# A change to a kernel

A Trainium2 kernel in raw Bass. Each change is traced through the code before it is run; then its result is given, and at the end why.

## The inputs

From the reference program:

~~~python
kernel_name = 'mk_macaron_d2_jaxref_r8_ef87c6'
~~~

The reference program's inputs, by name, type and shape:

~~~text
L0_attn_x: float32 [16, 256, 128]
L0_attn_qkv_weight: float32 [384, 128]
L0_attn_proj_weight: float32 [128, 128]
L0_attn_proj_bias: float32 [128]
L0_ffn_k0: bool [256, 512]
L0_ffn_k1: bool [512, 512]
L0_ffn_k2: bool [512, 128]
L0_ffn_s0: float32 []
L0_ffn_s1: float32 []
L0_ffn_s2: float32 []
L1_attn_past_states: float32 [2, 1, 256, 128]
L1_attn_Wq: float32 [128, 128]
L1_attn_bq: float32 [128]
L1_attn_Wk: float32 [128, 128]
L1_attn_bk: float32 [128]
L1_attn_Wv: float32 [128, 128]
L1_attn_bv: float32 [128]
L1_attn_Wo: float32 [128, 128]
L1_attn_bo: float32 [128]
L1_attn_Wrq: float32 [128, 128]
L1_attn_brq: float32 [128]
L1_attn_Wrk: float32 [128, 128]
L1_attn_brk: float32 [128]
L1_attn_Wrv: float32 [128, 128]
L1_attn_brv: float32 [128]
L1_attn_Wg: float32 [256, 128]
L1_attn_bg: float32 [128]
L1_ffn_Wr: float32 [128, 8]
L1_ffn_br: float32 [8]
L1_ffn_W1: float32 [8, 128, 512]
L1_ffn_b1: float32 [8, 512]
L1_ffn_W2: float32 [8, 512, 128]
L1_ffn_b2: float32 [8, 128]
~~~

## The kernel

This version passes the check below. Parts that the changes do not touch are left out, as marked.

~~~python
from contextlib import ExitStack
import concourse.bass as bass
from concourse import mybir
F32 = mybir.dt.float32
F32R = mybir.dt.float32r
U8 = mybir.dt.uint8
U32 = mybir.dt.uint32
ALU = mybir.AluOpType
ACT = mybir.ActivationFunctionType
AX = mybir.AxisListType
P = 128
BATCH, SEQ, C = 16, 256, 128
# ... lines 13 to 17 left out
HB = 4
LN_EPS = 1e-5
LIN_EPS = 1e-15
NE = 8
NH = 16
D = C // NH
NG = 4
PAST = 2
SCALE = float(1.0 / (D ** 0.5))
BT = SEQ // P
# ... lines 28 to 30 left out
def stats_vector(v, nc, b, s, layer):
# ... lines 32 to 37 left out
    nc.vector.tensor_tensor(diff, even[:, :, 1], odd[:, :, 1], ALU.subtract).then_inc(done, 1)
# ... lines 39 to 65 left out
FFN_XT, FFN_Y, FFN_YT = 4, 5, 6
def ffn_tensor(pe, nc, b, s):
    bank = b.banks
    def turn_x(c):
# ... lines 70 to 72 left out
        for j in range(CT):
            mm = pe.transpose(bank[:, FFN_XT, P * j:P * j + P], b.xn[:, j, :], b.ident[:, :])
        mm.then_inc(s["xt_full"], 1)
    def first(c):
# ... lines 77 to 83 left out
    def middle(c, m):
        for k in range(HB):
# ... lines 86 to 89 left out
            mm = pe.matmul(bank[:, m, :], w, b.h_lo[:, k, :], start=False, stop=k == HB - 1)
        mm.then_inc(s["z_full"], 1)
    def last(c):
        pe.wait_ge(s["y_copied"], c + 1)
        for k in range(HB):
            pe.wait_ge(s["z_split"], 8 * c + 5 + k)
            pe.matmul(bank[:, FFN_Y, :], b.k2[:, k, :], b.g_hi[:, k, :], start=k == 0, stop=False)
            mm = pe.matmul(bank[:, FFN_Y, :], b.k2[:, k, :], b.g_lo[:, k, :], start=False, stop=k == HB - 1)
        mm.then_inc(s["y_full"], 1)
    def turn_y(c):
        pe.wait_ge(s["y_copied"], c + 2)
        pe.wait_ge(s["x_added"], c + 1)
        for j in range(CT):
            mm = pe.transpose(bank[:, FFN_YT, P * j:P * j + P], b.y[:, P * j:P * j + P], b.ident[:, :])
        mm.then_inc(s["yt_full"], 1)
# ... lines 105 to 125 left out
def ffn_scalar(act, nc, b, s):
    bank = b.banks
    stats_scalar(act, nc, b, s)
    act.sem_inc(s["y_copied"], 1)
# ... lines 130 to 158 left out
def ffn_vector(v, nc, b, s, layer):
    bank = b.banks
    stats_vector(v, nc, b, s, layer)
    v.sem_inc(s["x_added"], 1)
# ... lines 163 to 168 left out
    def x_lo(c):
        v.wait_ge(s["x_hi"], c + 1)
        nc.vector.tensor_tensor(b.xl[:, :], bank[:, FFN_XT, :], b.xh[:, :].bitcast(F32),
                                ALU.subtract).then_inc(s["x_split"], 1)
    def relu_lo(n, m, hi, lo):
        v.wait_ge(s["z_hi"], n + 1)
        nc.vector.scalar_tensor_tensor(lo[:, m, :], bank[:, m, :], 0.0, hi[:, m, :].bitcast(F32),
                                       ALU.max, ALU.subtract).then_inc(s["z_split"], 1)
    def add(c):
        v.wait_ge(s["yt_full"], c + 1)
        xs = b.xc[:, bass.ds(c, 1), :]
        nc.vector.tensor_tensor(xs, xs, bank[:, FFN_YT:FFN_YT + 1, :], ALU.add).then_inc(s["x_added"], 1)
        v.wait_ge(s["x_added"], c + 2)
        for j in range(CT):
            nc.vector.bn_stats(b.bn[:, bass.ds(c * CT + j, 1), :], b.x[:, bass.ds(c * CT + j, 1), :]).then_inc(b.bn_done, 1)
# ... lines 184 to 209 left out
LIN_XT, LIN_Q, LIN_KV, LIN_SUM, LIN_NUM = 0, 1, 2, 4, 6
def lin_tensor(pe, nc, b, s):
    bank = b.banks
    with pe.Fori(0, NCH) as c:
        pe.wait_ge(s["xn_ready"], c + 1)
        pe.wait_ge(s["x_added"], c + 1)
        for j in range(CT):
            mm = pe.transpose(bank[:, LIN_XT, P * j:P * j + P], b.xn[:, j, :], b.ident[:, :])
        mm.then_inc(s["xt_full"], 1)
        pe.wait_ge(s["xt_ready"], c + 1)
        for half in range(2):
            for j in range(2):
                t = 2 * half + j
                mm = pe.matmul(bank[:, LIN_KV + half, 256 * j:256 * j + 256], b.xT[:, P * t:P * t + P],
                               b.wkv0[:, :], start=True, stop=True)
            mm.then_inc(s["kv_full"], 1)
        pe.matmul(bank[:, LIN_Q, :], b.wq0[:, :], b.xT[:, :], start=True, stop=True).then_inc(s["q_full"], 1)
        for e in range(2):
            pe.wait_ge(s["kv_ready"], 2 * c + e + 1)
            for j in range(2):
                t = 2 * e + j
                mm = pe.matmul(bank[:, LIN_SUM + e, 0:256], b.kv[:, t, 0:P], b.kv[:, t, P:3 * P],
                               start=j == 0, stop=j == 1)
            mm.then_inc(s["sum_full"], 1)
# ... lines 234 to 240 left out
        for e in range(2):
            pe.wait_ge(s["ratio_ready"], 2 * c + e + 1)
            for j in range(2):
# ... lines 244 to 246 left out
                mm = pe.matmul(bank[:, LIN_XT, P * t:P * t + P], b.ones[0:1, 0:P], b.pb0[0:1, :],
                               start=False, stop=True)
        mm.then_inc(s["y_full"], 1)
def lin_scalar(act, nc, b, s):
    bank = b.banks
# ... lines 252 to 262 left out
def lin_vector(v, nc, b, s, layer):
    bank = b.banks
    stats_vector(v, nc, b, s, layer)
    v.sem_inc(s["x_added"], 1)
# ... lines 267 to 269 left out
    def attend(c):
# ... lines 271 to 274 left out
        for e in range(2):
            v.wait_ge(s["ratio_full"], 2 * c + e + 1)
            sl = slice(SEQ * e, SEQ * e + SEQ)
            nc.vector.tensor_scalar(b.rec[:, sl], bank[:, LIN_NUM + e, SEQ:2 * SEQ], LIN_EPS, None, ALU.add).then_inc(s["den"], 1)
            v.wait_ge(s["den"], 2 * c + e + 1)
            nc.vector.reciprocal(b.rec[:, sl], b.rec[:, sl]).then_inc(s["inv"], 1)
# ... lines 281 to 283 left out
    def add(c):
        v.wait_ge(s["y_full"], c + 1)
        xs = b.xc[:, bass.ds(c, 1), :]
        nc.vector.tensor_tensor(xs, xs, bank[:, LIN_XT:LIN_XT + 1, :], ALU.add).then_inc(s["x_added"], 1)
        v.wait_ge(s["x_added"], c + 2)
        for j in range(CT):
            nc.vector.bn_stats(b.bn[:, bass.ds(c * CT + j, 1), :], b.x[:, bass.ds(c * CT + j, 1), :]).then_inc(b.bn_done, 1)
# ... lines 291 to 303 left out
MOE_XT, MOE_LG = 6, 7
MOE_Y, MOE_YT = (4, 6), (5, 7)
# ... lines 306 to 313 left out
def moe_gpsimd(pool, nc, b, s):
    w2 = b.w2_raw[:, :, :].rearrange("p k c -> p (k c)")
    def split(e, half, part):
# ... lines 317 to 320 left out
        else:
            pool.wait_ge(s["weights_hi"], 2 * e + part - 1)
            nc.gpsimd.tensor_tensor(w_lo, raw, w_hi.bitcast(F32), ALU.subtract).then_inc(s["weights_split"], 1)
    def hi(n):
        pool.wait_ge(s["z_gelu"], HB * n + HI_GPSIMD + 1 + HB)
        pool.wait_ge(s["h_used"], HB * n + HI_GPSIMD + 1)
        pool.sem_inc(s["passed"], 1)
        nc.gpsimd.tensor_copy(b.h_hi[:, HI_GPSIMD, :], b.h_raw[:, HI_GPSIMD, :]).then_inc(s["hi_gpsimd"], 1)
    def expert(e, half):
# ... lines 330 to 332 left out
        pool.sem_inc(s["passed"], 1)
# ... lines 334 to 338 left out
    pool.sem_inc(s["weights_split"], 2)
# ... lines 340 to 348 left out
def moe_tensor(pe, nc, b, s):
    bank = b.banks
    pe.sem_inc(s["h_used"], HB)
    pe.sem_inc(s["lg_full"], 1)
    pe.sem_inc(s["yt_full"], 1)
    with pe.Fori(0, NCH) as c:
        pe.wait_ge(s["xn_ready"], c + 1)
        pe.wait_ge(s["x_split"], c + 1)
        for j in range(CT):
            mm = pe.transpose(bank[:, MOE_XT, P * j:P * j + P], b.xn[:, j, :], b.ident[:, :])
        mm.then_inc(s["xt_full"], 1)
        pe.wait_ge(s["xt_ready"], c + 1)
        pe.wait_ge(s["lg_ready"], c + 1)
        for j in range(CT):
            mm = pe.matmul(bank[:, MOE_LG, NE * j:NE * j + NE], b.xT[:, P * j:P * j + P], b.wr[:, :],
                           start=True, stop=True)
        mm.then_inc(s["lg_full"], 1)
    def first(n, c, m, half):
# ... lines 367 to 381 left out
    def turn_y(n, parity):
        pe.wait_ge(s["y_copied"], n + 1 + 2)
        pe.wait_ge(s["x_added"], n + 1)
        for j in range(CT):
            mm = pe.transpose(bank[:, MOE_YT[parity], P * j:P * j + P], b.y[:, P * j:P * j + P], b.ident[:, :])
        mm.then_inc(s["yt_full"], 1)
    def step(e, c, parity, half, edge=None):
# ... lines 389 to 417 left out
def moe_scalar(act, nc, b, s):
    bank = b.banks
    stats_scalar(act, nc, b, s)
    act.sem_inc(s["z_gelu"], HB)
    act.sem_inc(s["y_copied"], 2)
# ... lines 423 to 429 left out
    def gelu(n, e, m):
        act.wait_ge(s["z_full"], HB * n + m + 1)
        act.wait_ge(s["h_split"], HB * n + m + 1)
        act.sem_inc(s["passed"], 1)
        nc.scalar.activation(b.h_raw[:, m, :], bank[:, m, :], ACT.Gelu,
                             bias=b.b1[:, bass.ds(4 * e + m, 1)]).then_inc(s["z_gelu"], 1)
    def hi(n, m):
        act.wait_ge(s["z_gelu"], HB * n + m + 1 + HB)
        act.wait_ge(s["h_used"], HB * n + m + 1)
        act.sem_inc(s["passed"], 1)
# ... lines 440 to 447 left out
    def y_copy(n, e, parity):
        act.wait_ge(s["h_used"], HB * n + HB + HB)
        act.wait_ge(s["yt_full"], n + 1)
        act.sem_inc(s["passed"], 1)
        nc.scalar.activation(b.y[:, :], bank[:, MOE_Y[parity], :], ACT.Identity,
                             bias=b.b2[:, bass.ds(e, 1)]).then_inc(s["y_copied"], 1)
    def expert(e, last=False):
# ... lines 455 to 468 left out
def moe_vector(v, nc, b, s, layer):
    bank = b.banks
    stats_vector(v, nc, b, s, layer)
    v.sem_inc(s["h_split"], HB)
    v.sem_inc(s["x_added"], 2)
    for name in ("x_split", "lg_ready"):
        v.sem_inc(s[name], 1)
# ... lines 476 to 480 left out
    def route(c):
        v.wait_ge(s["x_hi"], c + 1)
        nc.vector.tensor_tensor(b.xl_all[:, bass.ds(c * CH, CH)], bank[:, MOE_XT, :],
                                b.xh_all[:, bass.ds(c * CH, CH)].bitcast(F32), ALU.subtract).then_inc(s["x_split"], 1)
# ... lines 485 to 488 left out
        v.sem_inc(s["passed"], 1)
# ... lines 490 to 492 left out
        nc.vector.tensor_tensor(diff, b.top[:, :, 1], b.top[:, :, 0], ALU.subtract).then_inc(s["rt_diff"], 1)
# ... lines 494 to 525 left out
    def lo(n, m):
# ... lines 527 to 532 left out
        nc.vector.tensor_tensor(b.h_lo[:, m, :], b.h_raw[:, m, :], b.h_hi[:, m, :].bitcast(F32),
                                ALU.subtract).then_inc(s["h_split"], 1)
    def hi(n):
        v.wait_ge(s["z_gelu"], HB * n + HI_VECTOR + 1 + HB)
        v.wait_ge(s["h_used"], HB * n + HI_VECTOR + 1)
        v.sem_inc(s["passed"], 1)
        nc.vector.tensor_copy(b.h_hi[:, HI_VECTOR, :], b.h_raw[:, HI_VECTOR, :]).then_inc(s["hi_vector"], 1)
    def add(n, e, c, parity):
        v.wait_ge(s["yt_full"], n + 2)
        v.wait_ge(s["x_added"], n + 2)
        for j in range(CT):
            xs = b.x[:, bass.ds(c * CT + j, 1), :]
            ins = nc.vector.scalar_tensor_tensor(xs, bank[:, MOE_YT[parity]:MOE_YT[parity] + 1, P * j:P * j + P],
                                                 b.wfe[:, bass.ds(c * CT * NE + j * NE + e, 1)], xs,
                                                 ALU.mult, ALU.add)
        ins.then_inc(s["x_added"], 1)
    def step(n, e, c, parity):
# ... lines 550 to 572 left out
    step(n, NE - 2, NCH - 1, 1)
    step(n + 1, NE - 1, 0, 0)
    with v.Fori(0, NCH // 2 - 2) as i:
        step(n + 2 * i + 2, NE - 1, 2 * i + 1, 1)
        step(n + 2 * i + 3, NE - 1, 2 * i + 2, 0)
    step(n + NCH - 2, NE - 1, NCH - 3, 1)
    add(NE * NCH - 2, NE - 1, NCH - 2, 0)
    add(NE * NCH - 1, NE - 1, NCH - 1, 1)
    v.wait_ge(s["x_added"], NE * NCH + 2)
    with v.Fori(0, TILES) as t:
# ... lines 583 to 641 stand in the diff
            beside = side[g, (2 * n + u) % per_group]
            yield from beside[0:1]
            if n > 1:
# ... lines 645 to 662 stand in the diff
        self.n = {}
        self.mark = {}
    def add(self, key, k=1):
        self.n[key] = self.n.get(key, 0) + k
    def at(self, key):
# ... lines 668 to 685 stand in the diff
        pass
    elif kind in ("k", "q", "rq"):
        k.add("s")
        k.add("split")
        if kind == "k":
            k.add("masked")
    elif kind == "mix":
# ... lines 693 to 735 stand in the diff
    k = Counts()
    pe.sem_inc(s["pv_done"], P_SLOTS // 2)
    pe.sem_inc(s["flipped"], PV_SLOTS)
    pe.wait_ge(b.loaded["att"], 16 * b.n_loads["att"])
    pe.wait_ge(s["sel_ready"], 2)
    units = []
# ... lines 742 to 748 stand in the diff
        if uses_st:
            pe.wait_ge(s["st_free"], k.at("st") + 1)
            st = ST_BANK + 2 * k.slot("st", ST_SLOTS)
# ... lines 752 to 758 stand in the diff
                elif first:
                    pe.wait_ge(s["s_free"], k.mark["q", 0] + 1 + S_SLOTS)
                    pe.wait_ge(s["masked"], NG * k.at("prep") + NG + 1)
# ... lines 762 to 779 stand in the diff
            for n in range(4):
                h = 4 * g + 2 * (u % 2) + n // 2
                if kind == "own":
                    lhs, rhs = b.k_own[:, h, tiles[n % 2]], b.q_own[:, g, :]
                else:
                    at = SEQ * (u // 2) + P * (n % 2)
                    lhs, rhs = b.k_rec[:, h, at:at + P], b.q_rec[:, g, :]
                mm = pe.matmul(bank[:, st + n // 2, SEQ * (n % 2):SEQ * (n % 2) + SEQ], lhs, rhs,
                               start=True, stop=True)
# ... lines 789 to 806 stand in the diff
                mm = pe.transpose(bank[:, pv_bank, SEQ + P * j:SEQ + P * j + P],
                                  b.pvs[:, k.slot("flip", PV_SLOTS), tiles[j]], b.ident[:, :])
            mm.then_inc(s["flipped"], 1)
            k.mark["flip_" + kind] = k.at("flip")
        elif what == "past" and kind == "k":
            pe.matmul(out_s[0:QK, :], b.wrk[:, g, :], b.pastT[:, :], start=True, stop=True).then_inc(s["s_full"], 1)
        elif what == "past":
            for n in range(PAST * BT):
                out = bank[:, st, P * n:P * n + P]
                pe.matmul(out, b.pastT[:, P * n:P * n + P], b.wrv[:, :], start=True, stop=False)
# ... lines 817 to 823 stand in the diff
            w = {"k": b.wk, "q": b.wq, "rq": b.wrq}[kind]
            rhs = b.outT[:, :] if kind == "rq" else b.xT[:, 0:SEQ]
            pe.matmul(out_s[0:QK, 0:SEQ], w[:, g, :], rhs, start=True, stop=True).then_inc(s["s_full"], 1)
            k.mark[kind, g] = k.at("s")
        elif what == "prep" and kind == "x":
            pe.wait_ge(s["xn_ready"], k.at("prep") + 1)
            for j in range(BT):
                mm = pe.transpose(bank[:, st, tiles[j]], b.xn[:, j, :], b.ident[:, :])
            mm.then_inc(s["st_full"], 1)
            k.mark["xT"] = k.at("st")
        elif what == "prep" and kind == "v":
            for j in range(BT):
                mm = pe.matmul(bank[:, st, tiles[j]], b.xT[:, tiles[j]], b.wv[:, :], start=True, stop=True)
            mm.then_inc(s["st_full"], 1)
        elif what == "own" and kind == "ctx":
            pe.wait_ge(s["normed"], k.mark["flip_own"] + 1 + PV_SLOTS)
# ... lines 840 to 848 stand in the diff
            pe.wait_ge(s["normed"], k.mark["flip_start"] + PV_SLOTS)
            for j in range(BT):
                mm = pe.transpose(bank[:, st, tiles[j]], b.rctx[:, j, :], b.ident[:, :])
# ... lines 852 to 860 stand in the diff
            pe.transpose(out_s[:, 0:P], b.mixd[:, tiles[g]], b.ident[:, :]).then_inc(s["s_full"], 1)
    run_prologue(k, body)
    run_steps(pe, k, body)
def att_scalar(act, nc, b, s):
    bank = b.banks
    stats_scalar(act, nc, b, s)
# ... lines 867 to 873 stand in the diff
            act.wait_ge(s["pv_done"], k.at("save") + 1 + P_SLOTS // 2)
            act.wait_ge(s["flipped"], k.at("save") + 1)
            nc.scalar.copy(b.pvs[:, k.slot("save", PV_SLOTS), :], bank[:, pv_bank, 0:SEQ]).then_inc(s["pv_saved"], 1)
            return
        if kind in ("k", "q", "rq"):
            act.wait_ge(s["s_full"], k.at("s") + 1)
            width = PAST * SEQ if what == "past" else SEQ
            if what == "prep" and kind == "k":
                act.wait_ge(s["masked"], k.at("masked") - NG + 1)
            dst = {"k": b.k_parts, "q": b.q_own, "rq": b.q_rec}[kind]
            bias = b.brk if what == "past" else {"k": b.bk, "q": b.bq, "rq": b.brq}[kind]
            nc.scalar.activation(dst[0:QK, g, 0:width], bank[0:QK, S_BANK + k.slot("s", S_SLOTS), 0:width],
                                 ACT.Identity, bias=bias[0:QK, g:g + 1]).then_inc(s["s_hi"], 1)
            return
# ... lines 888 to 894 stand in the diff
            nc.scalar.activation(b.p[:, k.slot("unit", P_SLOTS), :].rearrange("p (a n) -> p a n", a=2),
                                 bank[:, st:st + 2, :], ACT.Exp, scale=SCALE).then_inc(s["st_free"], 1)
        elif what == "past":
            nc.scalar.copy(b.v_rec[:, :, :, 0:D],
                           bank[:, st, :].rearrange("p (n h d) -> p n h d", h=NH, d=D)).then_inc(s["st_free"], 1)
        elif kind == "v":
            nc.scalar.copy(b.v_own[:, :, :, 0:D],
                           bank[:, st, 0:SEQ].rearrange("p (n h d) -> p n h d", h=NH, d=D)).then_inc(s["st_free"], 1)
        elif kind == "x":
            nc.scalar.copy(b.xT[:, 0:SEQ], bank[:, st, 0:SEQ]).then_inc(s["st_free"], 1)
        elif what == "own" and kind == "ctx":
            nc.scalar.activation(b.ctxT[:, :], bank[:, st, 0:SEQ], ACT.Identity,
                                 bias=b.bv[:, 0:1]).then_inc(s["st_free"], 1)
        elif what == "fin" and kind == "ctx":
            nc.scalar.activation(b.rcT[:, :], bank[:, st, 0:SEQ], ACT.Identity,
                                 scale=1.0 / PAST).then_inc(s["st_free"], 1)
# ... lines 911 to 919 stand in the diff
    act.wait_ge(s["half_bg"], 1)
    run_prologue(k, body)
    run_steps(act, k, body)
def att_gpsimd(pool, nc, b, s):
    pool.wait_ge(b.loaded["att"], 16 * b.n_loads["att"])
# ... lines 925 to 935 stand in the diff
            for h in range(4):
                out = b.k_rec[0:QK, 4 * g + h, :] if what == "past" else b.k_own[0:QK, 4 * g + h, :]
                width = PAST * SEQ if what == "past" else SEQ
                ins = nc.gpsimd.tensor_scalar(out, b.k_parts[0:QK, g, 0:width].bitcast(F32), b.headmask[0:QK, h:h + 1],
                                              1.0, ALU.mult, ALU.mult)
            ins.then_inc(s["masked"], 1)
    run_prologue(k, body)
    run_steps(pool, k, body)
def att_vector(v, nc, b, s, layer):
    bank = b.banks
    stats_vector(v, nc, b, s, layer)
    v.sem_inc(s["s_free"], S_SLOTS)
    v.sem_inc(s["normed"], PV_SLOTS)
    v.wait_ge(b.loaded["att"], 16 * b.n_loads["att"])
    nc.vector.tensor_copy(b.k_rec[QK:P, :, :].rearrange("p h (a n) -> p (h a) n", a=PAST),
                          b.sel[QK:P, NH:NH + NH * PAST, None].to_broadcast([32, NH * PAST, SEQ])).then_inc(s["sel_ready"], 1)
    nc.vector.tensor_scalar(b.bg[:, :], b.bg[:, :], 0.5, None, ALU.mult).then_inc(s["half_bg"], 1)
    k = Counts()
    def xn(entry):
        for j in range(BT):
            ins = normalise(nc, b, b.xn[:, j, :], bass.ds(entry * BT + j, 1))
        ins.then_inc(s["xn_ready"], 1)
    xn(0)
    def body(what, kind, g, u, t, e):
# ... lines 960 to 976 stand in the diff
        elif kind in ("k", "q", "rq"):
            v.wait_ge(s["s_hi"], k.at("split") + 1)
            width = PAST * SEQ if what == "past" else SEQ
            dst = {"k": b.k_parts, "q": b.q_own, "rq": b.q_rec}[kind]
            bias = b.brk if what == "past" else {"k": b.bk, "q": b.bq, "rq": b.brq}[kind]
            rows = slice(32, 64) if kind == "k" else slice(64, 96)
            part = dst[rows, g, 0:width]
            nc.vector.scalar_tensor_tensor(part, src[rows, 0:width], bias[rows, g:g + 1], part.bitcast(F32),
                                           ALU.add, ALU.subtract).then_inc(s["s_free"], 1)
        elif what == "flip":
            n = k.at("flip")
# ... lines 988 to 993 left out
            ctx = b.ctx if kind == "own" else b.rctx
            out = ctx[:, :, 32 * g:32 * g + 32].rearrange("p j (h d) -> p j h d", d=D)
            inv = inv[:, :, :, None].to_broadcast([P, BT, 4, D])
            if kind == "own" or u == 0:
                nc.vector.tensor_tensor(out, acc[:, :, :, 0:D], inv, ALU.mult).then_inc(s["normed"], 1)
            else:
                nc.vector.tensor_tensor(b.rec_tmp[:, :, :, :], acc[:, :, :, 0:D], inv, ALU.mult).then_inc(s["scaled"], 1)
                v.wait_ge(s["scaled"], k.at("scaled") + 1)
                nc.vector.tensor_tensor(out, out, b.rec_tmp[:, :, :, :], ALU.add).then_inc(s["normed"], 1)
        elif what == "fin" and kind == "ctx":
# ... lines 1004 to 1022 stand in the diff
            nc.vector.bn_stats(b.bn[:, bass.ds(tile, 1), :], xs).then_inc(b.bn_done, 1)
    run_prologue(k, body)
    run_steps(v, k, body)
def macaron(nc, a, out):
    with ExitStack() as ctx:
        def sb(name, shape, dt=F32):
            return ctx.enter_context(nc.sbuf_tensor(name, shape, dt))
        def sems(prefix, names):
            return {n: ctx.enter_context(nc.semaphore(f"{prefix}_{n}")) for n in names}
# ... lines 1032 to 1063 left out
        b.wkv0 = sb("wkv0", [P, 2 * C])
        b.wp0 = sb("wp0", [P, C])
        b.pb0 = sb("pb0", [1, C])
        b.blockmask = sb("blockmask", [P, 2 * C])
# ... lines 1068 to 1071 left out
        b.rec, b.ratio, b.qT = (work[:, n * CH:(n + 1) * CH] for n in (4, 5, 6))
# ... lines 1073 to 1091 left out
        b.wg = sb("wg", [P, 2, C])
# ... lines 1093 to 1097 left out
        b.q_own, b.q_rec = (sb(n, [P, NG, SEQ], F32R) for n in ("q_own", "q_rec"))
        b.k_parts = sb("k_parts", [QK, NG, PAST * SEQ], F32R)
        b.m_own, b.m_rec = (sb(n, [P, BT, QK + P], F32R) for n in ("m_own", "m_rec"))
        b.mx_own = sb("mx_own", [P, BT, 4])
        b.mx_rec = sb("mx_rec", [P, BT, 8])
        b.p = work[:, :].rearrange("p (k n) -> p k n", k=P_SLOTS)
        b.v_own = sb("v_own", [P, BT, NH, VW])
        b.v_rec = sb("v_rec", [P, PAST * BT, NH, VW])
        b.pvs = sb("pvs", [P, 2, SEQ])
# ... lines 1107 to 1113 stand in the diff
            "ffn": [(b.k0u[:, :, :], a["L0_ffn_k0"].rearrange("(h p) n -> p h n", p=P)),
                    (b.k1u[:, :, :], a["L0_ffn_k1"].rearrange("(k p) n -> p k n", p=P)),
                    (b.k2u[:, :, :], a["L0_ffn_k2"].rearrange("(k p) n -> p k n", p=P)),
                    (b.sc[:, 0:3], a["s_cols"]), (b.ident[:, :], a["ident"])],
            "lin": [(b.wq0[:, :], a["wqkv0_t"][:, 0:C]), (b.wkv0[:, :], a["wqkv0_t"][:, C:3 * C]),
                    (b.wp0[:, :], a["wproj0_t"]), (b.pb0[:, :], a["L0_attn_proj_bias"].rearrange("(o f) -> o f", o=1)),
                    (b.blockmask[:, :], a["blockmask"])],
# ... lines 1121 to 1136 left out
        x_in = [ctx.enter_context(nc.semaphore(f"x_in{c}")) for c in range(NCH)]
        b.bn_done = ctx.enter_context(nc.semaphore("bn_done"))
        x_out = ctx.enter_context(nc.semaphore("x_out"))
# ... lines 1140 to 1173 left out
        def _(pool):
            nc.gpsimd.memset(b.ones[:, :], 1.0).then_inc(setup["fills"], 1)
            nc.gpsimd.memset(b.kv[:, :, 2 * C:3 * C], 1.0).then_inc(setup["fills"], 1)
            nc.gpsimd.memset(b.v_own[:, :, :, D:D + 1], 1.0).then_inc(setup["fills"], 1)
            nc.gpsimd.memset(b.v_rec[:, :, :, D:D + 1], 1.0).then_inc(setup["fills"], 1)
            nc.gpsimd.memset(b.v_own[:, :, :, D + 1:VW], 0.0).then_inc(setup["fills"], 1)
            nc.gpsimd.memset(b.v_rec[:, :, :, D + 1:VW], 0.0).then_inc(setup["fills"], 1)
            nc.gpsimd.memset(b.m_own[:, :, :].bitcast(F32), 0.0).then_inc(setup["fills"], 1)
            nc.gpsimd.memset(b.m_rec[:, :, :].bitcast(F32), 0.0).then_inc(setup["fills"], 1)
# ... lines 1183 to 1200 left out
        def _(v):
# ... lines 1202 to 1207 left out
            nc.vector.tensor_tensor(sign, pos, neg, ALU.subtract).then_inc(setup["signs"], 1)
# ... lines 1209 to 1212 left out
            nc.vector.tensor_tensor(b.k0f[:, :], b.k0u[:, 0, :], b.k0u[:, 1, :], ALU.subtract).then_inc(setup["diff"], 1)
# ... lines 1214 to 1287 left out
~~~

## The check

Each version is built for the chip and then run in the instruction-level simulator with its race detector on. The run must end, and the outputs must be finite and agree with the reference within bounds. A version can fail by a data race, a semaphore race, a deadlock, NaN or inf, wrong values, a read of memory that it has not written, or a refusal by the build. The simulator fills memory that was never written with NaN and refuses most reads of bytes that still belong to an earlier tile. The race detector takes semaphore waits and drains, with what follows from them, as order. Queue order serves between TensorE's matmuls and transposes, except in the row-tile case below; on another engine it does not order a compute instruction's write after an earlier compute instruction's read, whatever the distance. It also counts as data races, when nothing orders them, two engines on one PSUM bank and 32-partition quadrant, reads included; two matmuls from different row tiles of one tiling mode into one bank and quadrant; and two Pool instructions in which different Q7 cores both read or both write the same 16 partitions, the cores being counted from each operand's start partition. A wait on an engine's compute instruction covers its earlier compute instructions. Most reads of SBUF or PSUM bytes last written under another tensor's name are refused, padding included.

## Change 1, to the kernel above

~~~diff
--- before.py
+++ after.py
@@ -583,59 +583,68 @@
         nc.vector.bn_stats(b.bn[:, bass.ds(t, 1), :], b.x[:, bass.ds(t, 1), :]).then_inc(b.bn_done, 1)
 ATT_SEMS = STATS_SEMS + ["xn_ready", "sel_ready", "s_full", "s_hi", "s_free", "st_full", "st_free", "masked",
                          "shift_hi", "shift_cols", "pv_done", "pv_saved", "flipped", "inv", "scaled", "normed",
-                         "half_bg", "kept", "mix"]
+                         "half_bg", "kept", "kept_older", "mix"]
 S_BANK, ST_BANK, PV_BANK = 0, 2, 6
 QK = 96
 S_SLOTS, ST_SLOTS, PV_SLOTS = 2, 2, 2
 P_SLOTS = 6
 def maxima(kind, g):
-    return [("max", kind, g, h, t) for h in range(4 if kind == "rec" else 2) for t in range(BT)]
-def step_order(own, rec, prep, fin):
+    return [("max", kind, g, h, t) for h in range(4 if kind in ("rec", "rnext") else 2) for t in range(BT)]
+def step_order(own, mid, rec, prep, fin):
     kinds = (["own"] if own else []) + (["rec"] if rec else [])
     if not kinds:
         yield from (("fin", kind, g, 0, 0) for kind, g in (("ctx", 0), ("gate", 0), ("mix", 0), ("mix", 1)))
         return
     pairs = [(kind, g, half) for g in range(NG) for kind in kinds for half in range(PAST if kind == "rec" else 1)]
     per_group = 2 * len(pairs) // NG
+    last_at = per_group - 1
     side = {(g, at): [] for g in range(NG) for at in range(per_group)}
-    start = []
+    tail_turn = []
     for g in range(NG):
-        if own:
-            ahead = maxima("own", g + 1) if g + 1 < NG else maxima("next", 0) if prep else []
-            turn = [("turn", "own", g + 1, 0, 0)] if g + 1 < NG else [("turn", "next", 0, 0, 0)] if prep else []
+        ahead = rec_next = turn = rec_turn = []
+        if own and (g + 1 < NG or prep):
+            name = ("own", g + 1) if g + 1 < NG else ("next", 0)
+            ahead, turn = maxima(*name), [("shift",) + name + (0, 0), ("turn",) + name + (0, 0)]
+        if rec and g + 1 < NG or mid and g + 1 == NG:
+            name = ("rec", g + 1) if g + 1 < NG else ("rnext", 0)
+            rec_next, rec_turn = maxima(*name), [("shift",) + name + (0, 0), ("turn",) + name + (0, 0)]
         if own and rec:
-            rec_now, rec_next = maxima("rec", g), maxima("rec", g + 1) if g + 1 < NG else []
-            side[g, 0] += rec_now[6:8] if g > 0 else rec_now[2:4]
-            side[g, 1] += rec_now[4:8] if g == 0 else []
-            side[g, 1] += ahead[0:1] + [("turn", "rec", g, 0, 0)] + ahead[1:2]
-            side[g, 2] += ahead[2:4]
-            side[g, 3] += rec_next[0:2] + turn
-            side[g, 4] += rec_next[2:4]
-            side[g, 5] += rec_next[4:6]
-            start += rec_now[0:2] if g == 0 else []
+            side[g, 1] += ahead[0:3]
+            side[g, 2] += ahead[3:4] + turn[0:1]
+            side[g, 3] += rec_next[0:2] + turn[1:2] + rec_next[2:3]
+            side[g, 4] += rec_next[3:4]
+            side[g, 5] += rec_next[4:7]
+            if g + 1 < NG:
+                side[g + 1, 0] += rec_next[7:8] + rec_turn[0:1]
+                side[g + 1, 1] += rec_turn[1:2]
         elif own:
-            side[g, 0] += ahead
-            side[g, 1] += turn
+            side[g, 0] += ahead + turn[0:1]
+            side[g, 1] += rec_next[0:1] + turn[1:2] + rec_next[1:7]
         else:
-            ahead = maxima("rec", g + 1) if g + 1 < NG else []
             for at in range(4):
-                side[g, at] += ahead[2 * at:2 * at + 2]
-            side[g, 3] += [("turn", "rec", g + 1, 0, 0)] if ahead else []
-            start += maxima("rec", 0) + [("turn", "rec", 0, 0, 0)] if g == 0 else []
+                side[g, at] += rec_next[2 * at:2 * at + 2]
+            if g + 1 < NG:
+                side[g, 3] += rec_turn
+        if g + 1 == NG and rec_next:
+            tail_turn = [rec_next[7:8] if own else [], rec_turn[0:1], rec_turn[1:2]]
     if fin:
-        start += [("fin", "ctx", 0, 0, 0)]
-        side[0, 0] += [("fin", "gate", 0, 0, 0)]
-        for j in range(BT):
-            side[1, 2 + j] += [("fin", "mix", j, 0, 0)]
-    if rec:
-        side[1, 3] += [("keep", "out", 0, 0, 0)]
+        side[0, 0] += [("fin", "ctx", 0, 0, 0)]
+        side[0, 2] += [("fin", "gate", 0, 0, 0)]
+        side[1, 0] += [("fin", "mix", 0, 0, 0)]
+        side[1, last_at] += [("fin", "mix", 1, 0, 0)]
+    if mid or rec:
+        side[1, last_at] += [("keep", "out", 0, 0, 0)]
     if prep:
         side[0, 0] += [("norm", "x", 0, 0, 0)]
         side[0, 1] += [("prep", "x", 0, 0, 0)]
-        for g in range(NG - 1):
+    for g in range(NG - 1):
+        if prep:
             side[g + 1, 0] += [("prep", "k", g, 0, 0)]
             side[g + 1, 1] += [("prep", "q", g, 0, 0)]
-    yield from start
+        if mid:
+            side[g + 1, min(4, last_at)] += [("mid", "rq", g, 0, 0)]
+    if mid:
+        yield "mid", "out", 0, 0, 0
     for n, (kind, g, half) in enumerate(pairs):
         for u in range(2):
             yield "unit", kind, g, 2 * half + u, 0
@@ -645,18 +654,33 @@
                 yield ("flip" if u else "save",) + pairs[n - 2] + (0,)
             if n > 0 and u:
                 yield ("pv",) + pairs[n - 1] + (0,)
-            yield from beside[1:]
-    before, last = pairs[-2] + (0,), pairs[-1] + (0,)
-    own_last = [("own", "ctx", 0, 0, 0), ("own", "out", 0, 0, 0)] if own else [None, None]
-    early = own_last if rec else [None, None]
-    late = [None, None] if rec else own_last
-    last_k, last_q, v = [(("prep",) + what + (0, 0)) if prep else None
-                         for what in (("k", NG - 1), ("q", NG - 1), ("v", 0))]
-    rq = [("own", "rq", g, 0, 0) if own else None for g in range(NG)]
-    tail = [last_k, early[0], ("save",) + before, ("pv",) + last, early[1], last_q, ("flip",) + before, v,
-            ("save",) + last]
-    tail += rq[0:2] + [("flip",) + last] + rq[2:4] if rec else [("flip",) + last] + late + rq
-    yield from (event for event in tail if event)
+                yield from beside[1:2]
+                yield ("pv",) + pairs[n - 1] + (1,)
+                yield from beside[2:]
+            else:
+                yield from beside[1:]
+    before, last = pairs[-2], pairs[-1]
+    own_ctx = [("own", "ctx", 0, 0, 0)] if own else []
+    last_max, last_shift, last_turn = tail_turn or ([], [], [])
+    last_k, last_q, v = [[("prep",) + what + (0, 0)] if prep else [] for what in (("k", NG - 1), ("q", NG - 1), ("v", 0))]
+    yield from last_max
+    yield from last_shift
+    yield from last_k
+    if rec:
+        yield from own_ctx
+    yield ("save",) + before + (0,)
+    yield ("pv",) + last + (0,)
+    yield from last_turn
+    yield ("pv",) + last + (1,)
+    yield from last_q
+    yield ("flip",) + before + (0,)
+    yield from v
+    yield ("save",) + last + (0,)
+    if mid:
+        yield "mid", "rq", NG - 1, 0, 0
+    yield ("flip",) + last + (0,)
+    if not rec:
+        yield from own_ctx
 class Counts:
     def __init__(self):
         self.base = {}
@@ -668,18 +692,20 @@
         return self.base.get(key, 0) + self.n.get(key, 0)
     def slot(self, key, slots):
         return self.n.get(key, 0) % slots
-def count_event(k, what, kind, u):
+def count_event(k, what, kind, u, t):
     if what == "max":
         k.add("s")
     elif what == "turn":
         k.add("st")
         k.add("turn")
+    elif what == "shift":
+        k.add("shift")
     elif what == "unit":
         k.add("st")
         k.add("unit")
         k.add("unit_pair", u % 2)
     elif what in ("pv", "save", "flip"):
-        k.add(what)
+        k.add(what, 1 if what != "pv" or t == 1 else 0)
         if what == "flip" and kind == "rec" and u == 1:
             k.add("scaled")
     elif what in ("keep", "norm"):
@@ -693,43 +719,40 @@
         k.add("s")
     else:
         k.add("st")
-def walk(k, kinds, body, e=0):
-    own, rec, prep, fin = (name in kinds for name in ("own", "rec", "prep", "fin"))
-    k.own, k.rec, k.prep, k.fin = own, rec, prep, fin
+STAGES = ("own", "mid", "rec", "fin", "prep")
+def walk(k, stages, body, e=0):
+    own, mid, rec, fin, prep = (name in stages for name in STAGES)
+    k.own, k.mid, k.rec, k.fin, k.prep = own, mid, rec, fin, prep
     k.mark = {"s_start": k.at("s"), "st_start": k.at("st"), "flip_start": k.at("flip")}
-    for what, kind, g, u, t in step_order(own, rec, prep, fin):
+    for what, kind, g, u, t in step_order(own, mid, rec, prep, fin):
         body(what, kind, g, u, t, e)
-        count_event(k, what, kind, u)
-    for name in ("own", "rec", "prep", "fin"):
-        k.add(name, int(name in kinds))
-STEADY = ("own", "rec", "prep", "fin")
+        count_event(k, what, kind, u, t)
+    for name in STAGES:
+        k.add(name, int(name in stages))
 def run_steps(eng, k, body):
     walk(k, ("own", "prep"), body, 0)
-    walk(k, ("own", "rec", "prep"), body, 1)
+    walk(k, ("own", "mid", "prep"), body, 1)
+    walk(k, ("own", "mid", "rec", "prep"), body, 2)
     per = Counts()
-    walk(per, STEADY, lambda *event: None)
+    walk(per, STAGES, lambda *event: None)
     before = dict(k.n)
-    with eng.Fori(0, BATCH - 3) as i:
+    with eng.Fori(0, BATCH - 4) as i:
         k.base = {key: i * n for key, n in per.n.items()}
-        walk(k, STEADY, body, i + 2)
+        walk(k, STAGES, body, i + 3)
     k.base = {}
-    k.n = {key: before.get(key, 0) + (BATCH - 3) * n for key, n in per.n.items()}
-    walk(k, ("own", "rec", "fin"), body, BATCH - 1)
-    walk(k, ("rec", "fin"), body, BATCH)
-    walk(k, ("fin",), body, BATCH + 1)
+    k.n = {key: before.get(key, 0) + (BATCH - 4) * n for key, n in per.n.items()}
+    walk(k, ("own", "mid", "rec", "fin"), body, BATCH - 1)
+    walk(k, ("mid", "rec", "fin"), body, BATCH)
+    walk(k, ("rec", "fin"), body, BATCH + 1)
+    walk(k, ("fin",), body, BATCH + 2)
 def run_prologue(k, body):
-    for g in range(NG):
-        body("past", "k", g, 0, 0, 0)
-        count_event(k, "past", "k", 0)
-    body("past", "v", 0, 0, 0, 0)
-    count_event(k, "past", "v", 0)
+    events = [("past", "k", g, 0, 0) for g in range(NG)] + [("past", "v", 0, 0, 0)]
     for kind, groups in (("x", 1), ("k", NG), ("q", NG), ("v", 1)):
-        for g in range(groups):
-            body("prep", kind, g, 0, 0, 0)
-            count_event(k, "prep", kind, 0)
-    for event in maxima("next", 0) + [("turn", "next", 0, 0, 0)]:
+        events += [("prep", kind, g, 0, 0) for g in range(groups)]
+    events += maxima("next", 0) + [("shift", "next", 0, 0, 0), ("turn", "next", 0, 0, 0)]
+    for event in events:
         body(*event, 0)
-        count_event(k, *event[0:2], 0)
+        count_event(k, event[0], event[1], 0, 0)
     k.add("prep")
 def att_tensor(pe, nc, b, s):
     bank = b.banks
@@ -742,7 +765,7 @@
     tiles = [slice(P * j, P * j + P) for j in range(BT)]
     def body(what, kind, g, u, t, e):
         uses_s = what == "max" or kind in ("k", "q", "rq", "mix")
-        uses_st = what in ("turn", "unit", "prep", "own", "past", "fin") and not uses_s
+        uses_st = what in ("turn", "unit", "prep", "own", "mid", "past", "fin") and not uses_s
         if uses_s:
             pe.wait_ge(s["s_free"], k.at("s") + 1)
             out_s = bank[:, S_BANK + k.slot("s", S_SLOTS), :]
@@ -752,7 +775,7 @@
         pv_bank = PV_BANK + k.slot(what, PV_SLOTS)
         if what == "max":
             first = u == 0 and t == 0
-            if kind != "rec":
+            if kind in ("own", "next"):
                 if first and kind == "own":
                     pe.wait_ge(s["s_free"], k.mark["s_start"] + S_SLOTS)
                     pe.wait_ge(s["masked"], NG * k.at("prep") + g + 1)
@@ -762,18 +785,21 @@
                 lhs, rhs = b.q_own[0:QK, g, tiles[t]], b.k_own[0:QK, 4 * g + 2 * u:4 * g + 2 * u + 2, :]
             else:
                 if first:
-                    pe.wait_ge(s["s_free"], k.mark["s_start"] + S_SLOTS - (NG - 1 if g == 0 else 0))
+                    at = k.mark["s_start"] if kind == "rec" else k.mark["rq", 0] + 1
+                    pe.wait_ge(s["s_free"], at + S_SLOTS)
                 lhs, rhs = b.q_rec[0:QK, g, tiles[t]], b.k_rec[0:QK, 4 * g + u, :]
             pe.matmul(out_s, lhs, rhs, start=True, stop=True).then_inc(s["s_full"], 1)
         elif what == "turn":
-            pe.wait_ge(s["shift_cols"], k.at("turn") + 1)
-            cols = b.m_rec if kind == "rec" else b.m_own
+            pe.wait_ge(s["shift_cols"], k.mark["shift_" + kind] + 1)
+            cols = b.m_rec if kind in ("rec", "rnext") else b.m_own
             for j in range(BT):
                 mm = pe.transpose(bank[:, st, tiles[j]], cols[:, j, 32 * g:32 * g + P].bitcast(F32), b.ident[:, :])
             mm.then_inc(s["st_full"], 1)
             k.mark["turn_" + kind, g] = k.at("st")
+        elif what == "shift":
+            k.mark["shift_" + kind] = k.at("shift")
         elif what == "unit":
-            if kind == "own" and g == 0 and u == 0:
+            if g == 0 and u == 0:
                 pe.wait_ge(s["st_free"], k.mark["st_start"] + ST_SLOTS)
             elif u == 0:
                 pe.wait_ge(s["st_free"], k.mark["turn_" + kind, g] + 1 + ST_SLOTS)
@@ -789,18 +815,19 @@
             mm.then_inc(s["st_full"], 1)
             units.append(k.at("st"))
         elif what == "pv":
-            pe.wait_ge(s["st_free"], units[1] + 1 + ST_SLOTS)
-            del units[0:2]
-            pe.wait_ge(s["normed"], k.at("pv") + 1)
+            if t == 0:
+                pe.wait_ge(s["st_free"], units[1] + 1 + ST_SLOTS)
+                del units[0:2]
+                pe.wait_ge(s["normed"], k.at("pv") + 1)
             first = 2 * k.n.get("pv", 0) % P_SLOTS
-            for tc in range(BT):
-                for j in range(4):
-                    h = 4 * g + j
-                    val = b.v_own[:, tc, h, :] if kind == "own" else b.v_rec[:, BT * u + tc, h, :]
-                    at = ((j % 2) * BT + tc) * SEQ
-                    mm = pe.matmul(bank[32 * j:32 * j + 32, pv_bank, 0:SEQ], val, b.p[:, first + j // 2, at:at + SEQ],
-                                   start=tc == 0, stop=tc == BT - 1)
-            mm.then_inc(s["pv_done"], 1)
+            for j in range(4):
+                h = 4 * g + j
+                val = b.v_own[:, t, h, :] if kind == "own" else b.v_rec[:, BT * u + t, h, :]
+                at = ((j % 2) * BT + t) * SEQ
+                mm = pe.matmul(bank[32 * j:32 * j + 32, pv_bank, 0:SEQ], val, b.p[:, first + j // 2, at:at + SEQ],
+                               start=t == 0, stop=t == BT - 1)
+            if t == BT - 1:
+                mm.then_inc(s["pv_done"], 1)
         elif what == "flip":
             pe.wait_ge(s["pv_saved"], k.at("flip") + 1)
             for j in range(BT):
@@ -817,7 +844,7 @@
                 mm = pe.matmul(out, b.ones[0:1, 0:P], b.brv[0:1, :], start=False, stop=True)
             mm.then_inc(s["st_full"], 1)
         elif kind in ("k", "q", "rq"):
-            if kind == "rq":
+            if kind == "rq" and g == 0:
                 pe.wait_ge(s["st_free"], k.mark["out"] + 1 + ST_SLOTS)
             elif kind == "k":
                 pe.wait_ge(s["st_free"], k.mark["xT"] + 1 + ST_SLOTS)
@@ -840,9 +867,8 @@
             for j in range(BT):
                 mm = pe.transpose(bank[:, st, tiles[j]], b.ctx[:, j, :], b.ident[:, :])
             mm.then_inc(s["st_full"], 1)
-            k.mark["ctx"] = k.at("st")
-        elif what == "own" and kind == "out":
-            pe.wait_ge(s["st_free"], k.mark["ctx"] + 1 + ST_SLOTS)
+        elif what == "mid" and kind == "out":
+            pe.wait_ge(s["st_free"], k.mark["st_start"] + ST_SLOTS)
             pe.matmul(bank[:, st, 0:SEQ], b.wo[:, :], b.ctxT[:, :], start=True, stop=True).then_inc(s["st_full"], 1)
             k.mark["out"] = k.at("st")
         elif what == "fin" and kind == "ctx":
@@ -852,9 +878,9 @@
             mm.then_inc(s["st_full"], 1)
             k.mark["rctx"] = k.at("st")
         elif what == "fin" and kind == "gate":
-            pe.wait_ge(s["kept"], k.at("fin") + 1)
+            pe.wait_ge(s["kept_older"], k.at("fin") + 1)
             pe.wait_ge(s["st_free"], k.mark["rctx"] + 1 + ST_SLOTS)
-            pe.matmul(bank[:, st, 0:SEQ], b.wg[:, 0, :], b.out_kept[:, :], start=True, stop=False)
+            pe.matmul(bank[:, st, 0:SEQ], b.wg[:, 0, :], b.out_older[:, :], start=True, stop=False)
             pe.matmul(bank[:, st, 0:SEQ], b.wg[:, 1, :], b.rcT[:, :], start=False, stop=True).then_inc(s["st_full"], 1)
         elif what == "fin" and kind == "mix":
             pe.wait_ge(s["mix"], 3 * k.at("fin") + 3)
@@ -867,7 +893,7 @@
     act.sem_inc(s["st_free"], ST_SLOTS)
     k = Counts()
     def body(what, kind, g, u, t, e):
-        if what in ("max", "pv", "flip", "keep", "norm") or kind == "mix":
+        if what in ("max", "shift", "pv", "flip", "keep", "norm") or kind == "mix":
             return
         if what == "save":
             pv_bank = PV_BANK + k.slot("save", PV_SLOTS)
@@ -888,7 +914,7 @@
         st = ST_BANK + 2 * k.slot("st", ST_SLOTS)
         act.wait_ge(s["st_full"], k.at("st") + 1)
         if what == "turn":
-            q = b.q_rec if kind == "rec" else b.q_own
+            q = b.q_rec if kind in ("rec", "rnext") else b.q_own
             nc.scalar.copy(q[QK:P, g, :], bank[QK:P, st, 0:SEQ]).then_inc(s["st_free"], 1)
         elif what == "unit":
             act.wait_ge(s["pv_done"], k.at("unit_pair") + 1)
@@ -911,9 +937,9 @@
         elif what == "fin" and kind == "gate":
             nc.scalar.activation(b.th[:, :], bank[:, st, 0:SEQ], ACT.Tanh, bias=b.bg[:, 0:1],
                                  scale=0.5).then_inc(s["st_free"], 1)
-        elif what == "own" and kind == "out":
+        elif what == "mid" and kind == "out":
             if k.rec:
-                act.wait_ge(s["kept"], k.at("rec") + 1)
+                act.wait_ge(s["kept"], k.at("mid"))
             nc.scalar.activation(b.outT[:, :], bank[:, st, 0:SEQ], ACT.Identity,
                                  bias=b.bo[:, 0:1]).then_inc(s["st_free"], 1)
     nc.scalar.copy(b.k_own[QK:P, :, :], b.sel[QK:P, 0:NH, None].to_broadcast([32, NH, SEQ])).then_inc(s["sel_ready"], 1)
@@ -925,11 +951,18 @@
     k = Counts()
     def body(what, kind, g, u, t, e):
         if what == "keep":
-            pool.wait_ge(s["st_free"], k.mark["st_start"] + ST_SLOTS)
             if k.fin:
                 pool.wait_ge(s["mix"], 3 * k.at("fin") + 3)
-            pool.sem_inc(s["passed"], 1)
-            nc.gpsimd.tensor_copy(b.out_kept[:, :], b.outT[:, :]).then_inc(s["kept"], 1)
+                pool.sem_inc(s["passed"], 1)
+            if k.rec:
+                nc.gpsimd.tensor_copy(b.out_older[:, :], b.out_kept[:, :]).then_inc(s["kept_older"], 1)
+                pool.wait_ge(s["kept_older"], k.at("rec") + 1)
+            if k.mid:
+                pool.wait_ge(s["st_free"], k.mark["out"] + 1 + ST_SLOTS)
+                pool.sem_inc(s["passed"], 1)
+                nc.gpsimd.tensor_copy(b.out_kept[:, :], b.outT[:, :]).then_inc(s["kept"], 1)
+        elif kind == "out":
+            k.mark["out"] = k.at("st")
         elif kind == "k":
             pool.wait_ge(s["s_free"], k.at("s") + 1 + S_SLOTS)
             pool.sem_inc(s["passed"], 1)
@@ -960,17 +993,17 @@
         src = bank[:, S_BANK + k.slot("s", S_SLOTS), :]
         if what == "max":
             v.wait_ge(s["s_full"], k.at("s") + 1)
-            out = b.mx_rec if kind == "rec" else b.mx_own
+            out = b.mx_rec if kind in ("rec", "rnext") else b.mx_own
             nc.vector.reduce_max(out[:, t, 2 * u:2 * u + 2], src.rearrange("p (a n) -> p a n", a=2),
                                  AX.X).then_inc(s["s_free"], 1)
             k.mark["max_" + kind] = k.at("s")
-        elif what == "turn":
+        elif what == "shift":
             v.wait_ge(s["s_free"], k.mark["max_" + kind] + 1 + S_SLOTS)
-            mx, cols = (b.mx_rec, b.m_rec) if kind == "rec" else (b.mx_own, b.m_own)
-            at, step = QK + 32 * g, 2 if kind == "rec" else 4
+            mx, cols = (b.mx_rec, b.m_rec) if kind in ("rec", "rnext") else (b.mx_own, b.m_own)
+            at, step = QK + 32 * g, 2 if kind in ("rec", "rnext") else 4
             hi, lo = cols[:, :, at:at + 16:step], cols[:, :, at + 1:at + 16:step]
             nc.vector.tensor_copy(hi, mx[:, :, :]).then_inc(s["shift_hi"], 1)
-            v.wait_ge(s["shift_hi"], k.at("turn") + 1)
+            v.wait_ge(s["shift_hi"], k.at("shift") + 1)
             nc.vector.tensor_tensor(lo, mx[:, :, :], hi.bitcast(F32), ALU.subtract).then_inc(s["shift_cols"], 1)
         elif what == "norm":
             xn(e + 1)
@@ -1004,19 +1037,19 @@
             k.mark["rcT"] = k.at("st")
         elif what == "fin" and kind == "gate":
             n = 3 * k.at("fin")
-            v.wait_ge(s["kept"], k.at("fin") + 1)
+            v.wait_ge(s["kept_older"], k.at("fin") + 1)
             v.wait_ge(s["st_free"], k.mark["rcT"] + 1 + ST_SLOTS)
-            nc.vector.tensor_tensor(b.mixd[:, :], b.rcT[:, :], b.out_kept[:, :], ALU.subtract).then_inc(s["mix"], 1)
+            nc.vector.tensor_tensor(b.mixd[:, :], b.rcT[:, :], b.out_older[:, :], ALU.subtract).then_inc(s["mix"], 1)
             v.wait_ge(s["mix"], n + 1)
             v.wait_ge(s["st_free"], k.at("st") + 1 + ST_SLOTS)
             nc.vector.scalar_tensor_tensor(b.mixd[:, :], b.th[:, :], 1.0, b.mixd[:, :],
                                            ALU.add, ALU.mult).then_inc(s["mix"], 1)
             v.wait_ge(s["mix"], n + 2)
-            nc.vector.scalar_tensor_tensor(b.mixd[:, :], b.mixd[:, :], 0.5, b.out_kept[:, :],
+            nc.vector.scalar_tensor_tensor(b.mixd[:, :], b.mixd[:, :], 0.5, b.out_older[:, :],
                                            ALU.mult, ALU.add).then_inc(s["mix"], 1)
         elif what == "fin" and kind == "mix":
             v.wait_ge(s["s_full"], k.at("s") + 1)
-            tile = (e - 2) * BT + g
+            tile = (e - 3) * BT + g
             xs = b.x[:, bass.ds(tile, 1), :]
             nc.vector.tensor_tensor(xs, xs, src[:, None, 0:P], ALU.add).then_inc(s["s_free"], 1)
             v.wait_ge(s["s_free"], k.at("s") + 1 + S_SLOTS)
@@ -1107,7 +1140,8 @@
         b.inv = sb("inv", [P, 2, BT, 4])
         b.rec_tmp = sb("rec_tmp", [P, BT, 4, D])
         b.ctx, b.rctx = sb("ctx", [P, BT, C]), sb("rctx", [P, BT, C])
-        b.outT, b.out_kept = (sb(n, [P, SEQ]) for n in ("outT", "out_kept"))
+        b.outT = sb("outT", [P, SEQ])
+        b.out_kept, b.out_older = b.wkv0[:, :], b.blockmask[:, :]
         b.th, b.mixd, b.ctxT = b.y[:, 0:SEQ], b.y[:, SEQ:2 * SEQ], b.xT[:, SEQ:2 * SEQ]
         b.rcT = b.xn[:, BT:2 * BT, :].rearrange("p j f -> p (j f)")
         loads = {
~~~

### Trace

1. Hunks in order.
- Semaphore `kept_older` is added.
- `step_order` gains stage `mid`. Group 0's recurrent maxima and turn move into the walk before (`rnext`), and `turn` splits into `shift` (DVE) and `turn` (PE, Act).
- `pv` splits into halves t=0 and t=1. The tail is rewritten.
- `count_event`, `walk`, `run_steps` and `run_prologue`: five stages, nine kinds of walk, loop of 12.
- PE: marks and waits for max, turn, unit, pv, rq, out and gate.
- Act: wait on `kept`. Pool: `keep` becomes two copies.
- DVE: `shift`, the gate on `out_older`, tile `e - 3`.
- Allocation: `out_kept` = `wkv0`, `out_older` = `blockmask`.

2. Stage counts. Walks are e=0 (own, prep), 1 (own, mid, prep), 2 (adds rec), 3..14 (all five), 15 (own, mid, rec, fin), 16 (mid, rec, fin), 17 (rec, fin), 18 (fin). Own runs in 0..15, mid in 1..16, rec in 2..17, fin in 3..18: 16 each. Tile `(e - 3) * BT + g` gives 0..31.

3. Do slots stay static through the loop? Per steady walk, s is 16 own/next maxima + 32 recurrent + 8 prep + 4 rq + 2 mix = 62, even. st is 24 units + 8 turns + 2 prep + 1 ctx + 1 out + 2 fin = 38, even. pv is 12, and 24 halves of `p` divide by 6. `k.add(what, 1 if what != "pv" or t == 1 else 0)` keeps both halves on one slot.

4. Split pv. Between t=0 and t=1 comes `beside[1:2]`, or the last turn in the tail. Those write S or ST banks, never 6 or 7. Flip of n-2 is issued before pv of n-1 and lies in the other bank. Start flags at t=0 therefore survive until t=1 accumulates. `pv_done` rises only on t=1, and Act's save waits for it. `normed` and the unit's `st_free` are waited at t=0 and cover both halves. Could the matmul between them starve? It needs an S slot from DVE or an ST slot from Act, and at times also Pool's `masked` or DVE's `shift_cols`. Act's unit n needs only pv n-3, so no cycle forms.

5. Shift and turn. DVE's later max overwrites `mx_rec` after shift read it; queue order does not settle that. PE's `pe.wait_ge(s["shift_cols"], k.mark["shift_" + kind] + 1)` stands before the next group's max of that kind (rec turn at side[g+1,1], next rec maxima from side[g+1,3]; own turn at side[g,3], next from side[g+1,1]). `s_full` carries the order back. The same path protects `m_rec` and `m_own` from overwrite during the transpose. In walk 1, side[3,1] holds one rnext max, the turn of next, then more, with the last max, shift and turn in the tail: also ordered.

6. `q_rec`. Mid rq g goes at side[g+1, 4] (or 1, or 3), after rec units of g. Act writes after `s_full` of a PE instruction behind those units. The rnext maxima wait for `k.mark["rq", 0] + 1 + S_SLOTS`. Rec maxima wait for `s_start + S_SLOTS`, covering rq 3 in the former tail. Units of group 0 have `st_start + ST_SLOTS`, covering the tail turn.

7. `ctxT` and `outT`. Own ctx in the tail waits on `flip_own`, whose flip has been issued by then (n = 11, u = 1 when rec is present). Mid out waits `st_start + ST_SLOTS`, so `ctxT` is complete. Act overwrites `outT` after the out matmul, which is behind rq 3 on PE, and after `kept >= k.at("mid")`: walk 2 needs 1, walk 16 needs 15, both delivered.

8. `fin`. `rctx` is read at side[0,0], before this walk's rec flips rewrite it. Batch in `out_older` during walk e: kept holds batch e-1 after walk e; older written in walk e-1 holds batch e-3. That matches. `kept_older >= fin + 1`: walk 3 needs 1 and walk 2 supplied it; walk 18 needs 16, supplied by walk 17. Pool overwrites `out_older` only after `mix >= 3*fin+3`, whose DVE chain has waited for Act's gate and thus PE's read.

9. Aliases. `wkv0` is [P, 256] and `blockmask` [P, 256], F32, equal to [P, SEQ]. Their lin readers precede the moe stage, through which Pool passes with waits. The copies are SBUF to SBUF, legal on Pool.

10. New same-engine read on Pool: `nc.gpsimd.tensor_copy(b.out_older[:, :], b.out_kept[:, :])` reads what the previous walk's Pool copy wrote with `.then_inc(s["kept"], 1)`. Pool never waits on `kept`. Is there an indirect order?
- Walk 2: Act's mid out waits `kept >= 1`. Prep k 0 (side[1,0]) then runs Act `s_hi`, DVE `s_free`, Pool wait, all before keep at side[1,5]. Ordered.
- Walks 3..16: Act's mid out waits on `kept`, then Act's later gate feeds DVE's `mix`, which Pool waits on. Ordered.
- Walk 17 (rec, fin): there is no mid event, so Act does not wait on `kept`. No prep k exists. Pool waits only `mix >= 3*14 + 3 = 45`.

11. What lies behind that `mix`? DVE waits `kept_older >= 15` and PE the same. The 15th increment belongs to walk 16's copy into `out_older`, issued before walk 16's copy into `out_kept` (the 16th `kept`). A wait covers earlier instructions of Pool, not this later one. The other waits in the chain are on PE, Act and DVE semaphores, and none of those engines ever waits for `kept >= 16`. `pool.sem_inc(s["passed"], 1)` is an increment, not a wait. The next wait, `kept_older >= k.at("rec") + 1`, comes after the reading copy.

12. So in walk 17 Pool reads `out_kept` after Pool's own write with no wait between that covers this write. Both copies start on partition 0, so each Q7 core reads only its own partitions. The Trainium skill's page on the GPSIMD engine warns of stale reads where a different core wrote the bytes, so silicon may well give right values here. The detector, however, counts waits and drains, and among compute instructions grants queue order only between TensorE's matmuls and transposes, except in the row-tile case. The pair is therefore a read-after-write race on all 128 partitions of `wkv0`. The distance is almost a whole walk, which leaves some doubt whether it is reported.

13. Weighing. Counts, slots, banks, liveness and batch alignment hold. The one open place is the drain-out walk 17, where the stage that carried the `kept` wait is gone. It occurs on every schedule, since the missing wait is static. The forecast is a data race on `out_kept` between two Pool copies; if same-queue read-after-write at that distance is accepted, the version passes.

Verdict before the run: it fails with a data race (chance of passing: 40 in 100).

### Result

The version failed with a data race.

~~~text
RaceCondition: Single-core race (core 0)
READ(wkv0) without proper synchronization with prior op WRITE(wkv0) which is Pool instruction #413, but this READ is only synchronized with Pool instructions through #412.
Prior Instruction I-2800 :  PL TensorCopy out=[dt.float32@wkv0_set:[[256, 128], [1, 256]]] in=[dt.float32@outT_set:[[256, 128], [1, 256]]]  update:S[att_kept]++1
Current Instruction I-2803 :  PL TensorCopy out=[dt.float32@blockmask_set:[[256, 128], [1, 256]]] in=[dt.float32@wkv0_set:[[256, 128], [1, 256]]]  update:S[att_kept_older]++1
~~~

## Trying a fix

Step 12 found this fault. I-2800 is walk 16's Pool write of `out_kept` (`wkv0`), instruction #413; I-2803 is walk 17's read of it into `out_older` (`blockmask`), ordered only through #412. Pool must wait for `kept` at `k.at("mid")`, here 16, before that read.

~~~diff
--- before.py
+++ after.py
@@ -956,4 +956,5 @@
                 pool.sem_inc(s["passed"], 1)
             if k.rec:
+                pool.wait_ge(s["kept"], k.at("mid"))
                 nc.gpsimd.tensor_copy(b.out_older[:, :], b.out_kept[:, :]).then_inc(s["kept_older"], 1)
                 pool.wait_ge(s["kept_older"], k.at("rec") + 1)
~~~

`k.at("mid")` counts the finished mid walks, hence the earlier copies into `out_kept`: 1 in walk 2, 2 at loop entry, 16 in walk 17. Every wait is already supplied by earlier Pool work, so no deadlock arises, and the next `kept` increment follows the wait. The remaining risk is a fault in walks 17 or 18 that this race hid; their waits and counts recount cleanly, so passing is likely. Chance of passing: 90 in 100.

The patched version passed the check.

The pass confirms that the race is gone and that no reported fault lay behind it in the last walks; the patched version was not run on a chip. The patch cures the fault. In walks 2 to 16 the order already came through Act's wait, so only walk 17 needed the new one, and Pool's own earlier copy supplies it. It gives up no part of the change, and the printed `keep` lines show no second place to mend.

## Why change 1 failed

The rule comes from the check: among compute instructions queue order serves only between TensorE's matmuls and transposes, except in the row-tile case, so a Pool compute instruction's read of an earlier Pool compute instruction's write needs a wait or a drain, direct or through other engines, that covers that write. Before the change `keep` only copied `outT` into `out_kept`; Pool never read its own copy, and PE and DVE, which did, waited for `kept`.

Harm on a chip is unlikely: both operands start at partition 0, so each Q7 core reads what it wrote, while the stale reads that the Trainium skill's GPSIMD page describes are of partitions that a different core wrote. Not run on a chip.

The trace in hindsight. The forecast was right, and by the real cause. Steps 10 to 12 decided it: they sorted the walks and found the `kept` wait missing only where `mid` is absent. Their numbers recount correctly. Step 1 is false in "nine kinds of walk": there are eight (seven written out plus the loop's). The result settles step 12's doubt whether a pair almost a walk apart is reported: it is. Step 9's "through which Pool passes with waits" rested partly on left-out lines. The counts of step 3 (62, 38, 12) and the batch alignment of step 8 hold, and the patched version passed with them unchanged.

To carry over. When a pipeline stage is added and one engine copies a buffer it wrote in an earlier walk, check each drain-out walk by itself: a wait that reached the reader through another stage's event vanishes where that stage is absent.
